# Phase-feature memory attention, then a top-two routed mixture-of-experts feed-forward layer

A Trainium2 kernel in raw Bass, and a series of changes to it. Each change is traced through the code, then its result is given.

The kernel cuts 4 sequences of 1024 tokens into 32 tiles of 128 tokens and runs a memory stage, a dispatch stage, a routed expert stage and a finish stage. In the memory stage TensorE puts phases into `ph`, ScalarE and VectorE turn them into sines and cosines in the four slots of `feat`, GpSimd weighs them, TensorE forms running sums in `nsum`, and VectorE multiplies these by the queries and reduces them. A tile's last row of sums is carried into the tile four later by an accumulating DMA. The dispatch stage works on groups of four tiles: silu, projection, residual, normalisation, choice of experts, and a scatter of rows into a table in DRAM. Every engine has its own instruction stream, and hand-written semaphores whose counts grow by tile or by group order the streams.

## The inputs

The reference program's inputs, by name, type and shape:

~~~text
L0_attn_x: float32 [4, 1024, 128]
L0_attn_W_in: float32 [128, 416]
L0_attn_conv_k: float32 [4, 1, 160]
L0_attn_theta: float32 [1, 1, 32, 4, 8]
L0_attn_decay_slopes: float32 [28]
L0_attn_anchor_slopes: float32 [4]
L0_attn_score_scale: float32 [32]
L0_attn_W_re: float32 [4, 4]
L0_attn_W_im: float32 [4, 4]
L0_attn_norm_scale: float32 [8]
L0_attn_W_out: float32 [128, 128]
L0_ffn_router_w: float32 [8, 128]
L0_ffn_w_fc: float32 [8, 512, 128]
L0_ffn_w_proj: float32 [8, 128, 512]
L0_ffn_shared_fc: float32 [512, 128]
L0_ffn_shared_proj: float32 [128, 512]
~~~

## The kernel

This version passes the check below. Parts that the changes do not touch are left out, as marked.

~~~python
from collections import namedtuple
from contextlib import ExitStack
import concourse.bass as bass
from concourse import mybir
ALU = mybir.AluOpType
ACT = mybir.ActivationFunctionType
AX = mybir.AxisListType
F32 = mybir.dt.float32
F32R = mybir.dt.float32r
I32 = mybir.dt.int32
U32 = mybir.dt.uint32
P = 128
D = 128
B, L = 4, 1024
TPB = L // P
NT = B * TPB
K, H, M, KQ = 32, 4, 8, 4
REP = K // KQ
KH = K * H
HM = H * M
NF = KH * M
TAPS = 4
HALO = TAPS - 1
E, FF = 8, 512
FC = FF // P
NE = E + 1
GT = 4
BLANK = 4
KG = 64
GK = KH // KG
U = 4
NG = NT // GT
NTOK = B * L
SG = NG // 2
NCONST = 22 + GK * M + KG + TAPS * KH
ROWS = 256
FULL = -(-(2 * NTOK - E * (ROWS - 1)) // ROWS)
HALF = (2 * NTOK - FULL * ROWS + E * (P - 1)) // P
TILES = FULL + HALF
REGION = NTOK
TABLE = E * REGION + E * ROWS
RW = D + 2
XR = 3
NOWHERE = 1 << 20
ROUND = 12582912.0
TURN = 6.283185
HALF_PI = 1.5707963267948966
EPS = 1e-5
WARMING = 5
ROOT_SEED = 0x5F375A00
POWERS = (0, 1, 2, 4, 6)
STEPS = 3
MemoryStage = namedtuple("MemoryStage", "sync background scalar gpsimd tensor vector y_done y_last frac_done k_kept q_kept "
                         "prod_done later_in x_tok_in table_set fills")
DispatchStage = namedtuple("DispatchStage", "sync scalar gpsimd tensor vector sent tabled experts_in")
RoutedStage = namedtuple("RoutedStage", "sync scalar gpsimd tensor vector scattered x_kept rel_done banks kept")
FinishStage = namedtuple("FinishStage", "sync scalar tensor vector")
def build(nc, x, x_T, w_mem, w_query, consts, dist, tabs, W_out, router_T, w_up, w_down, out):
    with ExitStack() as c:
        def sb(name, shape, dt=F32):
            return c.enter_context(nc.sbuf_tensor(name, shape, dt))
# ... lines 62 to 74 left out
        table = nc.dram_tensor("table_scratch", (TABLE, RW), F32, kind="Internal").ap()
        pick_dram = nc.dram_tensor("pick_scratch", (2 * NTOK, D), F32, kind="Internal").ap()
# ... lines 77 to 86 left out
        @block.sync
        def _(sp):
            mem.sync(sp)
            mem.background(sp, dis.sync)
# ... lines 91 to 99 left out
        @block.gpsimd
        def _(pool):
            tail, rest = dis.gpsimd(pool)
            mem.gpsimd(pool, tail)
# ... lines 104 to 119 left out
class Setup:
    def __init__(self, nc, c):
        def sb(name, shape, dt=F32):
            return c.enter_context(nc.sbuf_tensor("setup_" + name, shape, dt))
        QK = KQ * HM
# ... lines 125 to 136 left out
class Early:
    def __init__(self, nc, c):
        def sb(name, shape, dt=F32):
            return c.enter_context(nc.sbuf_tensor("dispatch_" + name, shape, dt))
        MOST = REGION // ROWS
# ... lines 142 to 178 left out
def memory(nc, outer, once, x_T, w_mem, w_query, consts_d, dist_d, tabs, W_out, router_T, x,
           x_tok, y_all, ident, tri, rows, w_out, routerT, table):
    with ExitStack() as c:
        def sb(name, shape, dt=F32):
            return c.enter_context(nc.sbuf_tensor("memory_" + name, shape, dt))
        def ps(name, shape):
            return c.enter_context(nc.psum_tensor("memory_" + name, shape, F32))
        def sem(name):
            return outer.enter_context(nc.semaphore("memory_" + name))
# ... lines 188 to 190 left out
        QK = KQ * HM
# ... lines 192 to 220 left out
        halo_set = sem("halo_set")
        ones_set = sem("ones_set")
        dchain = sem("dchain")
        pchain = sem("pchain")
        soft_in = sem("soft_in")
        soft_exp = sem("soft_exp")
        coef_done = sem("coef_done")
        th_made = sem("th_made")
        th_scaled = sem("th_scaled")
        wconv_made = sem("wconv_made")
        wq_made = sem("wq_made")
        z_done = sem("z_done")
        z_read = sem("z_read")
# ... lines 234 to 251 left out
        carry_due = sem("carry_due")
        carried = [sem(f"carried{b}") for b in range(B)]
        sum_done = sem("sum_done")
        prod_done = sem("prod_done")
        rows_kept = sem("rows_kept")
        red_done = sem("red_done")
        y_done = sem("y_done")
        y_last = sem("y_last")
        warmed = sem("warmed")
        blanked = sem("blanked")
        table_set = sem("table_set")
        HL = L // 2
        FILLS = TABLE // (P * BLANK)
        FIRST_FILL = 11
        CHUNKS = ((0, 256), (256, 512), (512, 1024))
        pq_v = pq[:].rearrange("p u c -> p (u c)")
        PART = CHUNKS[0][1]
        PARTS = L // PART
        z_at = [nsum[:, n * 512:n * 512 + HALO + PART] for n in range(PARTS)]
        p_at = (nsum[:, 0:256], pq_v[:, 0:256], pq_v)
        INVERT = {4: 0, 8: 1, 12: 2, 16: 3, 20: 4, 24: 5}
# ... lines 273 to 277 left out
        def sync(s):
# ... lines 279 to 288 left out
            s.dma_start(dist[:, CHUNKS[0][1]:], dist_d[:, CHUNKS[0][1]:]).then_inc(dist_in[1], 16)
            s.dma_start(rows[:], tabs[:, 2 * P:]).then_inc(later_in, 16)
            s.dma_start(w_out[:], W_out).then_inc(later_in, 16)
            s.dma_start(routerT[:], router_T).then_inc(later_in, 16)
        def background(s, weights):
            s.wait_ge(blanked, 1)
# ... lines 295 to 309 left out
        def scalar(act, tail):
            act.dma_start(consts[:], consts_d).then_inc(consts_in, 16)
            def exp_p(n):
                act.wait_ge(lp_ready, n + 1)
                a, e = CHUNKS[n]
                nc.scalar.activation(pT[:, a:e], lp[:, a:e], ACT.Exp).then_inc(p_exp, 1)
# ... lines 316 to 319 left out
            def k_first():
                act.wait_ge(k_done, 1)
                nc.scalar.copy(k_val[:, 0, 0:P], pq_v[:, 0:P]).then_inc(k_kept, 1)
            def k_rest():
                act.wait_ge(k_done, 2)
                nc.scalar.copy(k_val[:, 0, P:], pk[:, P:]).then_inc(k_kept, 1)
# ... lines 326 to 330 left out
            def rounding(i):
                act.wait_ge(ph_done, i + 1)
                if i >= U:
                    act.wait_ge(sum_done, 2 * (i - U) + 2)
                nc.scalar.activation(feat[:, i % U, 0], ph[:], ACT.Copy, bias=ROUND).then_inc(rnd_done, 1)
            def fold(i):
                act.wait_ge(frac_done, i + 1)
                nc.scalar.activation(feat[:, i % U, 1], feat[:, i % U, 0], ACT.Abs).then_inc(abs_done, 1)
            def sine(i):
                nc.scalar.activation(feat[:, i % U, 0], feat[:, i % U, 0], ACT.Sin, scale=TURN)
            def cosine(i):
                act.wait_ge(abs_done, i + 1)
                nc.scalar.activation(feat[:, i % U, 1], feat[:, i % U, 1], ACT.Sin, scale=-TURN, bias=half_pi[:]
                                     ).then_inc(feat_done, 1)
            def last_row(i, h):
                b = i % B
                act.wait_ge(prod_done, 2 * i + 1 + h)
                if i >= B:
                    act.wait_ge(carried[b], 16 * (i // B))
                nc.scalar.copy(last_rows[32 * b:32 * b + 32, h * NF:(h + 1) * NF], nsum[96:P, h * NF:(h + 1) * NF]
                               ).then_inc(rows_kept, 1)
            act.wait_ge(soft_in, 1)
            nc.scalar.activation(sp[:, 1:2], sp[:, 0:1], ACT.Exp).then_inc(soft_exp, 1)
            k_first()
            rounding(0)
            fold(0)
            k_rest()
            exp_p(0)
            nc.scalar.activation(warm[:], half_pi[:], ACT.Sin).then_inc(warmed, 1)
            act.wait_ge(warmed, 1)
            sine(0)
            keep_p(0)
            rounding(1)
            cosine(0)
# ... lines 365 to 393 left out
        def gpsimd(pool, tail):
            n = [0]
            def link(ins):
                n[0] += 1
                ins.then_inc(pchain, 1)
                pool.wait_ge(pchain, n[0])
            pool.wait_ge(consts_in, 16)
            pool.wait_ge(th_scaled, 1)
            nc.gpsimd.tensor_tensor(th_f[:].rearrange("p g (k m) -> p g k m", m=M),
                                    band.unsqueeze(1).unsqueeze(3).broadcast_to([P, GK, KG, M]),
                                    theta4[:].unsqueeze(2).broadcast_to([P, GK, KG, M]), ALU.mult
                                    ).then_inc(th_made, 1)
            pool.wait_ge(coef_done, 1)
            pool.wait_ge(wq_in, 16)
            def by_h(v):
                return v.unsqueeze(1).unsqueeze(3).broadcast_to([P, KQ, H, M])
            def qhm(v):
                return v.rearrange("p (q h m) -> p q h m", q=KQ, h=H)
            re, im = qhm(wq_raw[:, 0]), qhm(wq_raw[:, 1])
            nc.gpsimd.tensor_tensor(qhm(wq[:, 0]), im, by_h(ncoef[:, 0]), ALU.mult)
            nc.gpsimd.tensor_tensor(qhm(wq_t[:, 0]), re, by_h(ncoef[:, 1]), ALU.mult)
            nc.gpsimd.tensor_tensor(qhm(wq[:, 1]), re, by_h(coef[:, 0]), ALU.mult)
            link(nc.gpsimd.tensor_tensor(qhm(wq_t[:, 1]), im, by_h(ncoef[:, 1]), ALU.mult))
            nc.gpsimd.tensor_tensor(wq[:], wq[:], wq_t[:], ALU.add).then_inc(wq_made, 1)
            def weigh(i):
                j, b = i // B, i % B
                pool.wait_ge(feat_done, i + 1)
                pool.wait_ge(p_kept, 1 if j < 2 else 2 if j < 4 else 3)
                pv = p_tok[:, j, b, :].unsqueeze(2).broadcast_to([P, K, HM])
                for h in range(2):
                    v = feat[:, i % U, h].rearrange("p (k c) -> p k c", k=K)
                    nc.gpsimd.tensor_tensor(v, v, pv, ALU.mult).then_inc(wfeat_done, 1)
            def carry(i):
                b = i % B
                pool.wait_ge(wfeat_done, 2 * i + 2)
                pool.wait_ge(rows_kept, 2 * (i - B) + 2)
                nc.gpsimd.sem_inc(carry_due, 1)
                pool.dma_start(feat[0:1, i % U].rearrange("p h c -> p (h c)"), last_rows[32 * b + 31:32 * b + 32, :],
                               accum_op=ALU.add).then_inc(carried[b], 16)
            def scale(j):
                pool.wait_ge(red_done, GT * (j + 1))
                pool.wait_ge(inverted, j + 1)
                nc.gpsimd.tensor_tensor(
                    y_all[:, GT * j:GT * j + GT, :].rearrange("p b (k h) -> p b k h", h=H),
                    y_raw[:, j % 2].rearrange("p b (k h) -> p b k h", h=H),
                    inv_den[:, j].unsqueeze(3).broadcast_to([P, B, K, H]), ALU.mult).then_inc(y_done, 1)
            for i in range(NT):
                weigh(i)
                if i >= B:
                    carry(i)
                tail(i)
                if i % B == 3 and B < i < NT - 1:
                    scale(i // B - 1)
        def tensor(pe, tail):
            def scores(n):
                pe.wait_ge(x_in[min(n, 2)], 16)
                for b in range(B):
# ... lines 451 to 453 left out
            def value(j, t):
                if t == 0:
                    pe.wait_ge(x_in[0 if j < 2 else 1 if j < 4 else 2], 16)
                    pe.wait_ge(k_kept, j + 1)
                ins = nc.tensor.matmul(pk[:], wconv[:, t, :], xT[:, :, j * P + t:j * P + t + P],
                                       start=(t == 0), stop=(t == TAPS - 1))
                if t == TAPS - 1:
                    ins.then_inc(k_done, 1)
# ... lines 462 to 488 left out
            def queries(n):
# ... lines 490 to 493 left out
                elif n in (3, 6):
                    pe.wait_ge(den_kept, n // 3)
                pe.wait_ge(x_in[0 if n < 4 else 1 if n < 8 else 2], 16)
                for u in range(2):
                    j, b = (2 * n + u) // B, (2 * n + u) % B
# ... lines 499 to 501 left out
            def phases(i):
                j, b = i // B, i % B
                if i == 0:
                    pe.wait_ge(k_kept, 1)
                elif i == 1 or b == 0:
                    pe.wait_ge(k_kept, j + 2)
                if i:
                    pe.wait_ge(frac_done, i)
                for g in range(GK):
                    v = slice(g * KG, (g + 1) * KG)
                    last = nc.tensor.matmul(ph[:, g * 512:(g + 1) * 512], k_val[v, j % 2, b * P:(b + 1) * P],
                                            th_f[v, g, :], start=True, stop=True)
                last.then_inc(ph_done, 1)
            def sums(i, halves=(0, 1)):
                b = i % B
                if i >= B:
                    pe.wait_ge(carried[b], 16 * (i // B))
                for h in halves:
                    pe.wait_ge(wfeat_done, 2 * i + 1 + h)
                    if i:
                        pe.wait_ge(prod_done, 2 * i - 1 + h)
                        if i <= NT - B:
                            pe.wait_ge(rows_kept, 2 * i - 1 + h)
                    for q in range(2):
                        o = h * NF + q * 512
                        last = nc.tensor.matmul(nsum[:, o:o + 512], tri[:], feat[:, i % U, h, q * 512:(q + 1) * 512],
                                                start=True, stop=True)
                    last.then_inc(sum_done, 1)
# ... lines 530 to 546 left out
                value(1, t)
            phases(2)
            for i in range(NT):
                j, b = i // B, i % B
                if i == 0:
                    pe.wait_ge(p_kept, 1)
                    pe.wait_ge(z_read, PARTS)
                    sums(0, (0,))
                if i + 3 < NT:
                    phases(i + 3)
                if i == 0:
                    sums(0, (1,))
                if j + 2 < TPB:
                    value(j + 2, b)
                if b % 2 == 1 and i + 3 < NT:
                    queries((i + 1) // 2)
                if i:
                    sums(i)
# ... lines 565 to 571 left out
        def vector(dve, tail):
            n = [0]
            def link(ins):
                n[0] += 1
                ins.then_inc(dchain, 1)
                dve.wait_ge(dchain, n[0])
# ... lines 578 to 582 left out
            n[0] = 1
            nc.vector.memset(blank[:, :, D:D + 1].bitcast(U32), NOWHERE).then_inc(blanked, 1)
            dve.wait_ge(consts_in, 16)
            dve.wait_ge(w_arrived, 16)
# ... lines 587 to 589 left out
            link(nc.vector.tensor_scalar(sp[:, 2:3], slope, -1.0, None, ALU.mult))
            nc.vector.tensor_tensor(sp[:, 0:1], slope, sp[:, 2:3], ALU.min).then_inc(soft_in, 1)
            nc.vector.tensor_scalar(theta4[:].rearrange("p g m -> p (g m)"), theta_c, 0.15915494309189535, None,
                                    ALU.mult).then_inc(th_scaled, 1)
            link(nc.vector.tensor_tensor(coef[:].rearrange("p i h -> p (i h)"), norm8, diag8, ALU.mult))
            nc.vector.tensor_scalar(ncoef[:], coef[:], -1.0, None, ALU.mult).then_inc(coef_done, 1)
            dve.wait_ge(soft_exp, 1)
            ex, zt, z2, acc = sp[:, 1:2], sp[:, 3:4], sp[:, 4:5], sp[:, 5:6]
            link(nc.vector.tensor_scalar(zt, ex, 2.0, None, ALU.add))
            link(nc.vector.reciprocal(z2, zt))
            link(nc.vector.tensor_tensor(zt, z2, ex, ALU.mult))
            link(nc.vector.tensor_tensor(z2, zt, zt, ALU.mult))
            link(nc.vector.tensor_scalar(acc, z2, 1.0 / 17, 1.0 / 15, ALU.mult, ALU.add))
            for k in (13, 11, 9, 7, 5, 3, 1):
                link(nc.vector.tensor_scalar(acc, acc, z2, 1.0 / k, ALU.mult, ALU.add))
            link(nc.vector.tensor_scalar(acc, acc, zt, 2.0, ALU.mult, ALU.mult))
            link(nc.vector.tensor_scalar(sp[:, 6:7], slope, 0.0, None, ALU.max))
            link(nc.vector.tensor_scalar(sp[:, 7:8], acc, sp[:, 6:7], -1.0, ALU.add, ALU.mult))
            def filtered(n):
                dve.wait_ge(z_done, n + 1)
                v = lp[:, n * PART:(n + 1) * PART]
                link(nc.vector.tensor_scalar(v, z_at[n][:, 0:PART], taps[:, 0:1], None, ALU.mult))
                for t in range(1, TAPS):
                    ins = nc.vector.scalar_tensor_tensor(v, z_at[n][:, t:t + PART], taps[:, t:t + 1], v, ALU.mult, ALU.add)
                    if t < TAPS - 1:
                        link(ins)
                ins.then_inc(z_read, 1)
            def decayed(n):
                a, e = CHUNKS[n]
                dve.wait_ge(z_read, e // PART)
                link(nc.vector.tensor_scalar(lp[:, a:e], lp[:, a:e], 20.0, -20.0, ALU.min, ALU.max))
                if n < 2:
                    dve.wait_ge(dist_in[n], 16)
                nc.vector.scalar_tensor_tensor(lp[:, a:e], dist[:, a:e], sp[:, 7:8], lp[:, a:e], ALU.mult, ALU.add
                                               ).then_inc(lp_ready, 1)
            def denominators(h):
                cols = slice(h * HL, (h + 1) * HL)
                dve.wait_ge(p_exp, h + 2)
                if h:
                    dve.wait_ge(den_done, 1)
                nc.vector.tensor_tensor_scan(den[:, cols], one_row[:], pT[:, cols],
                                             den[:, HL - 1:HL] if h else 0.0, ALU.mult, ALU.add).then_inc(den_done, 1)
            def keep_den(h):
                dve.wait_ge(den_turned, h + 1)
                nc.vector.tensor_scalar(inv_den[:, 4 * h:4 * h + 4].rearrange("p j b k -> p (j b k)"), pq_v, 1e-4,
                                        None, ALU.max).then_inc(den_kept, 1)
            def invert(j):
                dve.wait_ge(den_kept, 1 + j // 4)
                v = inv_den[:, j].rearrange("p b k -> p (b k)")
                nc.vector.reciprocal(v, v).then_inc(inverted, 1)
            def q_part(n):
                dve.wait_ge(q_done, n + 1)
                nc.vector.tensor_copy(query[:, n % 2], pq[:]).then_inc(q_kept, 1)
            def fraction(i):
                dve.wait_ge(rnd_done, i + 1)
                v = feat[:, i % U, 0]
                nc.vector.scalar_tensor_tensor(v, v, -ROUND, ph[:], ALU.add, ALU.subtract).then_inc(frac_done, 1)
            def products(i):
                return prod if i <= NT - B else feat[:, (i - 1) % U]
            def read_out(i, halves=(0, 1)):
                j, b = i // B, i % B
                if b % 2 == 0:
                    dve.wait_ge(q_kept, i // 2 + 1)
                if 0 < i <= NT - B:
                    dve.wait_ge(red_done, i)
                for h in halves:
                    dve.wait_ge(sum_done, 2 * i + 1 + h)
                    nv = nsum[:, h * NF:(h + 1) * NF].rearrange("p (q r c) -> p q r c", q=KQ, r=REP)
                    qv = query[:, (i // 2) % 2, i % 2, h * QK:(h + 1) * QK].rearrange("p (q c) -> p q c", q=KQ)
                    nc.vector.tensor_tensor(products(i)[:, h, :].rearrange("p (q r c) -> p q r c", q=KQ, r=REP),
                                            nv, qv.unsqueeze(2).broadcast_to([P, KQ, REP, HM]), ALU.mult
                                            ).then_inc(prod_done, 1)
            def reduce(i):
                j, b = i // B, i % B
                dve.wait_ge(prod_done, 2 * i + 2)
                if b == 0 and j >= 2:
                    dve.wait_ge(y_done, j - 1)
                nc.vector.tensor_reduce(y_raw[:, j % 2, b, :], products(i)[:, 0:2].rearrange("p h (c m) -> p c h m", m=M),
                                        AX.XY, ALU.add).then_inc(red_done, 1)
            def scale_last(j):
                dve.wait_ge(red_done, GT * (j + 1))
                dve.wait_ge(inverted, j + 1)
                nc.vector.tensor_tensor(
                    y_all[:, GT * j:GT * j + GT, :].rearrange("p b (k h) -> p b k h", h=H),
                    y_raw[:, j % 2].rearrange("p b (k h) -> p b k h", h=H),
                    inv_den[:, j].unsqueeze(3).broadcast_to([P, B, K, H]), ALU.mult).then_inc(y_last, 1)
            fraction(0)
            filtered(0)
            decayed(0)
            filtered(1)
            decayed(1)
            filtered(2)
            fraction(1)
            filtered(3)
            fraction(2)
            q_part(0)
            for i in range(NT):
                j, b = i // B, i % B
                if b % 2 == 0 and 0 < i < NT - 2:
                    q_part(i // 2)
                if i == 0:
                    read_out(0, (0,))
                if i + 3 < NT:
                    fraction(i + 3)
                read_out(i, (0, 1) if i else (1,))
                if i in (4, 10):
                    keep_den(i // 10)
                if i < NT - B:
                    reduce(i)
                elif i == NT - B + 1:
                    reduce(i - 1)
                if i == 0:
                    decayed(2)
                if i in (2, 3):
                    denominators(i - 2)
                if i in INVERT:
                    invert(INVERT[i])
                if i == NT - 4:
                    q_part(NT // 2 - 1)
                tail(i)
            return reduce, invert, scale_last
        return MemoryStage(sync=sync, background=background, scalar=scalar, gpsimd=gpsimd, tensor=tensor, vector=vector,
                           y_done=y_done, y_last=y_last, frac_done=frac_done, k_kept=k_kept, q_kept=q_kept, prod_done=prod_done,
                           later_in=later_in, x_tok_in=x_tok_in, table_set=table_set, fills=FILLS)
def dispatch(nc, outer, early, mem, x_tok, y_all, ident, tri, rows, w_out, routerT, w_up, w_down, w1, w2,
             expert, start, table):
    MOST = REGION // ROWS
    LAST_REDUCES = {0: NT - 3, 1: NT - 2, 2: NT - 1}
    with ExitStack() as c:
        def sb(name, shape, dt=F32):
            return outer.enter_context(nc.sbuf_tensor("dispatch_" + name, shape, dt))
        def ps(name):
            return c.enter_context(nc.psum_tensor("dispatch_" + name, [P, GT * P], F32))
        def sem(name):
            return outer.enter_context(nc.semaphore("dispatch_" + name))
# ... lines 725 to 742 left out
        plr = ps("plr")
        pl, pr = plr[:, 0:GT * E], plr[:, GT * E:2 * GT * E + E]
        shared_in = sem("shared_in")
        experts_in = sem("experts_in")
        chain = sem("chain")
        ones_set = sem("ones_set")
        silu_done = sem("silu_done")
        yT_done = sem("yT_done")
        yT_kept = sem("yT_kept")
        proj_done = sem("proj_done")
        var_done = sem("var_done")
        root_done = sem("root_done")
        x1_done = sem("x1_done")
# ... lines 756 to 777 left out
        def group(g):
            return slice(g * GT, (g + 1) * GT)
        def sync(sp, e):
            arrived = shared_in if e == E else experts_in
            sp.dma_start(w1[:, e], w_up[:, e]).then_inc(arrived, 16)
            sp.dma_start(w2[:, e], w_down[:, e]).then_inc(arrived, 16)
        def tensor(pe):
            def turn_y(g):
# ... lines 786 to 788 left out
                else:
                    pe.wait_ge(mem.frac_done, NT)
                for t in range(GT):
                    last = nc.tensor.transpose(pa[:, t * P:(t + 1) * P], y_all[:, g * GT + t, :], ident[:])
                last.then_inc(yT_done, 1)
            def project(g):
# ... lines 795 to 797 left out
                else:
                    pe.wait_ge(mem.later_in, 48)
                for t in range(GT):
                    last = nc.tensor.matmul(pb[:, t * D:(t + 1) * D], syT[:, g % 2, t * P:(t + 1) * P], w_out[:],
# ... lines 802 to 858 left out
            def tail(i):
                if i == NT - 4:
                    turn_y(0)
                    project(0)
                elif i == NT - 3:
                    turn_y(1)
                elif i == NT - 2:
                    turn_x(0)
                    project(1)
                    route(0)
                elif i == NT - 1:
                    pe.wait_ge(ones_set, 1)
                    rank(0)
# ... lines 872 to 910 left out
        def scalar(act):
            def silu(g):
                if g < TPB - 2:
                    act.wait_ge(mem.y_done, g + 1)
                else:
                    act.wait_ge(mem.y_last, g - (TPB - 2) + 1)
                v = y_all[:, group(g), :]
                nc.scalar.activation(v, v, ACT.Silu).then_inc(silu_done, 1)
            def keep_y(g):
                act.wait_ge(yT_done, g + 1)
                if g >= 2:
                    act.wait_ge(proj_done, g - 1)
                nc.scalar.copy(syT[:, g % 2], pa[:]).then_inc(yT_kept, 1)
# ... lines 924 to 931 left out
            def slope(g):
                act.wait_ge(gap_done, g + 1)
                nc.scalar.activation(ratio[:], gap[:], ACT.Tanh, scale=0.5).then_inc(ratio_done, 1)
            def weigh(g):
                act.wait_ge(ratio_done, g + 1)
                nc.scalar.activation(xrow[:, 0, group(g), D + 1], ratio[:], ACT.Copy, scale=0.5, bias=0.5)
                nc.scalar.activation(xrow[:, 1, group(g), D + 1], ratio[:], ACT.Copy, scale=-0.5, bias=0.5
                                     ).then_inc(weight_done, 1)
            def relu(g, q):
                n = g * FC + q
                act.wait_ge(up_done, n + 1)
                if n >= 2:
                    act.wait_ge(hid_done, n - 1)
                nc.scalar.activation(srel[:, q % 2, :], sph[q % 2][:], ACT.Relu).then_inc(rel_done, 1)
            def square(g, q):
                act.wait_ge(rel_done, g * FC + q + 1)
                if g >= 2:
                    act.wait_ge(down_done, g - 1)
                nc.scalar.activation(shid[:, g % 2, q, :], srel[:, q % 2, :], ACT.Square).then_inc(hid_done, 1)
            def tail(i):
                if i in (12, 20):
                    silu(i // 8 - 1)
                if i == NT - 4:
                    keep_y(0)
                if i == NT - 3:
                    for g in range(2, NG - 2):
                        silu(g)
                    nc.scalar.copy(tri_r[:], tri[:])
                    nc.scalar.activation(ones_r[:], tri[:], ACT.Copy, bias=1.0, scale=0.0).then_inc(ones_set, 1)
                    keep_y(1)
            def rest():
                keep_x(0)
                second_row(0)
                slope(0)
                weigh(0)
                keep_y(2)
                for g in range(NG):
                    if 0 < g < NG - 1:
                        keep_x(g + 1)
                    relu(g, 0)
                    square(g, 0)
                    if 0 < g < NG - 1:
                        second_row(g + 1)
                    relu(g, 1)
                    if g == 0:
                        keep_x(1)
                    square(g, 1)
                    if g == 0:
                        second_row(1)
                    if 0 < g < NG - 1:
                        slope(g + 1)
                        weigh(g + 1)
                    relu(g, 2)
                    square(g, 2)
                    if g == 0:
                        slope(1)
                        weigh(1)
                    relu(g, 3)
                    square(g, 3)
                    if g in (2, 3):
                        silu(g + 4)
                    if g + 3 < NG:
                        keep_y(g + 3)
            return tail, rest
        def gpsimd(pool):
            def inverse_root(g):
                pool.wait_ge(var_done, g + 1)
                nc.gpsimd.tensor_tensor(root[:], var[:], minus_half[:], ALU.pow).then_inc(root_done, 1)
            def scatter(g):
                pool.wait_ge(row_done, g + 1)
                pool.wait_ge(weight_done, g + 1)
                pool.wait_ge(slot_done, g + 1)
                if g == 0:
                    pool.wait_ge(mem.table_set, 16 * mem.fills)
                for n in range(g * GT, (g + 1) * GT):
                    for r in range(2):
                        if n == g * GT + 2 and r == 1 and g + 2 in POWERS:
                            inverse_root(g + 2)
                        nc.gpsimd.indirect_dma_start(
                            out=table, in_=xrow[:, r, n, :], in_offset=None,
                            out_offset=bass.IndirectOffsetOnAxis(ap=slot[:, r, n:n + 1], axis=0)
                        ).then_inc(sent[r], 16)
            def tail(i):
                if i >= NT - 2:
                    inverse_root(i - (NT - 2))
            def rest():
                for g in range(NG):
                    scatter(g)
            return tail, rest
        def vector(dve):
            cnt = [0]
            def link(ins):
                cnt[0] += 1
                ins.then_inc(chain, 1)
                dve.wait_ge(chain, cnt[0])
            def constants():
                dve.wait_ge(mem.later_in, 48)
                nc.vector.memset(minus_half[:], -0.5)
                nc.vector.tensor_scalar(seen[:].rearrange("p s e -> p (s e)"), rows[:, 0:2 * E], 0.0, None, ALU.mult
                                        ).then_inc(seen_done, 1)
                nc.vector.tensor_scalar(off[:], iota8, float(REGION), -1.0, ALU.mult, ALU.add)
                nc.vector.tensor_scalar(steps[:, 0], rows[:, 0:MOST], float(ROWS), float(ROWS), ALU.mult, ALU.add)
                nc.vector.tensor_scalar(steps[:, 1], rows[:, 0:MOST], float(P), None, ALU.mult)
                nc.vector.memset(one8[:], 1.0)
                link(nc.vector.memset(used[:], 0.0))
            def tokens():
                for r in range(2):
                    last = nc.vector.tensor_scalar(xrow[:, r, :, D:D + 1].bitcast(U32), token.unsqueeze(2),
                                                   float(r * NTOK), None, ALU.add)
                link(last)
            def residual(g):
                dve.wait_ge(proj_done, g + 1)
                if g:
                    dve.wait_ge(x1_done, g)
                else:
                    dve.wait_ge(mem.x_tok_in, 16 * B)
                link(nc.vector.tensor_tensor(res[:].rearrange("p t c -> p (t c)"), pb[:],
                                             x_tok[:, group(g), :].rearrange("p t c -> p (t c)"), ALU.add))
                for t in range(GT):
                    last = nc.vector.bn_stats(stats[:, t, :], res[:, t, :])
                link(last)
                for t in range(GT):
                    last = nc.vector.bn_aggr(mv[:, t, :], stats[:, t, :])
                link(last)
                nc.vector.tensor_scalar(var[:], mv[:, :, 1], EPS, None, ALU.add).then_inc(var_done, 1)
            def normalise(g):
                dve.wait_ge(var_done, g + 1)
                if g in POWERS:
                    dve.wait_ge(root_done, POWERS.index(g) + 1)
                else:
                    link(nc.vector.tensor_scalar(bits[:], var[:].bitcast(I32), 1, None, ALU.logical_shift_right))
                    link(nc.vector.tensor_scalar(root[:].bitcast(I32), bits[:], -1.0, float(ROOT_SEED), ALU.mult, ALU.add))
                for n in range(1 if g in POWERS else STEPS):
                    link(nc.vector.tensor_tensor(newton[:, 0], var[:], root[:], ALU.mult))
                    link(nc.vector.scalar_tensor_tensor(newton[:, 1], newton[:, 0], -0.5, root[:], ALU.mult, ALU.mult))
                    link(nc.vector.scalar_tensor_tensor(root[:], newton[:, 1], 1.5, root[:], ALU.add, ALU.mult))
                for t in range(GT):
                    last = nc.vector.tensor_scalar(xrow[:, 0, g * GT + t, 0:D], res[:, t, :], mv[:, t, 0:1],
                                                   root[:, t:t + 1], ALU.subtract, ALU.mult)
                last.then_inc(x1_done, 1)
# ... lines 1072 to 1101 left out
            def add_shared(g):
                dve.wait_ge(down_done, g + 1)
                nc.vector.tensor_tensor(y_all[:, group(g), :], spo[:].rearrange("p (t c) -> p t c", c=D),
                                        xrow[:, 0, group(g), 0:D], ALU.add).then_inc(added, 1)
            def table_of_tiles():
                dve.wait_ge(total_done, 1)
                n_e = pr[:, GT * E:]
                link(nc.vector.tensor_tensor(fills[:], n_e.unsqueeze(2).broadcast_to([P, E, MOST]),
                                             steps[:, 0].unsqueeze(1).broadcast_to([P, E, MOST]), ALU.is_ge))
                link(nc.vector.tensor_reduce(whole[:, 0], fills[:], AX.X, ALU.add))
                link(nc.vector.tensor_tensor_scan(whole[:, 1], one8[:], whole[:, 0], 0.0, ALU.mult, ALU.add))
                link(nc.vector.tensor_scalar(stride[:], whole[:, 0], float(-ROWS), float(REGION), ALU.mult, ALU.add))
                link(nc.vector.tensor_tensor(past[:], rows[:, 0:FULL].unsqueeze(2).broadcast_to([P, FULL, E]),
                                             whole[:, 1].unsqueeze(1).broadcast_to([P, FULL, E]), ALU.is_ge))
                link(nc.vector.tensor_reduce(owner[:], past[:], AX.X, ALU.add))
                link(nc.vector.tensor_tensor(past[:], past[:], stride[:].unsqueeze(1).broadcast_to([P, FULL, E]),
                                             ALU.mult))
                link(nc.vector.tensor_reduce(moved[:], past[:], AX.X, ALU.add))
                nc.vector.tensor_scalar(expert[:, 0:FULL], owner[0:1, :], float(E - 1), None, ALU.min)
                nc.vector.scalar_tensor_tensor(start[:, 0:FULL], rows[0:1, 0:FULL], float(ROWS), moved[0:1, :], ALU.mult,
                                               ALU.add).then_inc(tabled, 1)
# ... lines 1123 to 1147 left out
                nc.vector.scalar_tensor_tensor(start[:, FULL:], rows[0:1, 0:n], float(P), moved[0:1, 0:n], ALU.mult,
                                               ALU.add).then_inc(tabled, 1)
            def tail(i):
                if i == 0:
                    constants()
                elif i == NT - 4:
                    tokens()
                    residual(0)
                elif i == NT - 3:
                    normalise(0)
                elif i == NT - 2:
                    residual(1)
                    choose(0)
            def rest(reduce, invert, scale_last):
                place(0)
                count(0)
                normalise(1)
                for g in range(NG):
                    if g >= 2:
                        add_shared(g - 2)
                    if g + 2 < NG:
                        residual(g + 2)
                    if g + 1 < NG:
                        choose(g + 1)
                    if g + 2 < NG:
                        normalise(g + 2)
                    if g + 1 < NG:
                        place(g + 1)
                        count(g + 1)
                    else:
                        table_of_tiles()
                    if g in LAST_REDUCES:
                        reduce(LAST_REDUCES[g])
                    if g == 0:
                        invert(TPB - 2)
                        scale_last(TPB - 2)
                    elif g == 2:
                        invert(TPB - 1)
                        scale_last(TPB - 1)
                add_shared(NG - 2)
                table_of_halves()
                add_shared(NG - 1)
            return tail, rest
        return DispatchStage(sync=sync, scalar=scalar, gpsimd=gpsimd, tensor=tensor, vector=vector,
                             sent=sent, tabled=tabled, experts_in=experts_in)
def routed(nc, outer, dis, ident, w1, w2, expert, start, table, pick_dram):
    HALVES = ROWS // P
    U = 4
    XU = 8
    with ExitStack() as c:
        def sb(name, shape, dt=F32):
            return c.enter_context(nc.sbuf_tensor("routed_" + name, shape, dt))
        def ps(name, shape):
            return c.enter_context(nc.psum_tensor("routed_" + name, shape, F32))
        def sem(name):
            return outer.enter_context(nc.semaphore("routed_" + name))
# ... lines 1204 to 1371 left out
def finish(nc, outer, rou, ident, y_all, eps, warm, pick_dram, out):
    with ExitStack() as c:
        def sb(name, shape, dt=F32):
            return c.enter_context(nc.sbuf_tensor("finish_" + name, shape, dt))
        def sem(name):
            return outer.enter_context(nc.semaphore("finish_" + name))
        PARTS = [(g, range(GT)) for g in range(NG - 1)] + [(NG - 1, range(0, 2)), (NG - 1, range(2, GT))]
        BY_DVE = (0, NG - 1, NG)
# ... lines 1380 to 1386 left out
        both = [c.enter_context(nc.psum_tensor(f"finish_both{g}", [P, GT * D], F32)) for g in range(NG)]
# ... lines 1388 to 1455 left out
            def normalise(g, half):
                if half == 0:
                    act.wait_ge(shift_done, g + 1)
                for t in (2 * half, 2 * half + 1):
                    last = nc.scalar.activation(xo[:, g, t, :], both[g][:, t * D:(t + 1) * D], ACT.Identity,
                                                bias=shift[:, g, t:t + 1], scale=rstd[:, g, t:t + 1])
                if half == 1:
                    last.then_inc(act_done, 1)
# ... lines 1464 to 1484 left out
            def invert(n):
                g, ts = PARTS[n]
                v = slice(ts.start, ts.stop)
                dve.wait_ge(std_done, n + 1)
                dve.wait_ge(var_done, n + 1)
                nc.vector.reciprocal(rstd[:, g, v], std[:, g, v]).then_inc(rstd_done, 1)
                dve.wait_ge(rstd_done, n + 1)
                nc.vector.scalar_tensor_tensor(shift[:, g, v], mv[:, g, v, 0], -1.0, rstd[:, g, v], ALU.mult, ALU.mult
                                               ).then_inc(shift_done, 1)
            def normalise(n):
                g, ts = PARTS[n]
                for t in ts:
                    last = nc.vector.tensor_scalar(xo[:, g, t, :], bank(n)[:, t * D:(t + 1) * D], mv[:, g, t, 0:1],
                                                   rstd[:, g, t:t + 1], ALU.subtract, ALU.mult)
                last.then_inc(dve_done, 1)
# ... lines 1500 to 1507 left out
def kernel(**inputs):
# ... lines 1509 to 1513 left out
    def flat(name):
        return np.asarray(inputs["L0_attn_" + name], np.float32)
# ... lines 1516 to 1519 left out
    consts[:, 0] = np.tile(np.concatenate([flat("decay_slopes"), flat("anchor_slopes")]), B)
    consts[:, 1] = np.tile(flat("score_scale"), B)
    consts[:, 2:6] = np.tile(conv[:, KH:KH + K].T, (B, 1))
# ... lines 1523 to 1525 left out
    consts[:, 22:38] = np.tile(flat("theta").reshape(GK, KG, M).transpose(1, 0, 2).reshape(KG, GK * M), (2, 1))
    consts[:, 38:102] = np.tile(np.eye(KG), (2, 1))
# ... lines 1528 to 1550 left out
    args = [nc.dram_tensor(n, a.shape, mb.dt.float32, kind="ExternalInput").ap() for n, a in arrays.items()]
    out = nc.dram_tensor("out", (B, L, D), mb.dt.float32, kind="ExternalOutput").ap()
# ... lines 1553 to 1556 left out
~~~

## The check

Each version is built for the chip and then run in the instruction-level simulator with its race detector on. The run must end, and the outputs must be finite and agree with the reference within bounds. A version can fail by a data race (a PSUM bank conflict among them), a semaphore race, a deadlock, NaN or inf, wrong values, a read of memory that it has not written, or a refusal by the build. The simulator fills memory that was never written with NaN and refuses most reads of bytes that still belong to an earlier tile.

## Change 1, to the kernel above

This one passes the check and is taken as given; a later change starts from it.

~~~diff
--- before.py
+++ after.py
@@ -224,6 +224,8 @@
         pchain = sem("pchain")
         soft_in = sem("soft_in")
         soft_exp = sem("soft_exp")
+        soft_inv = sem("soft_inv")
+        soft_done = sem("soft_done")
         coef_done = sem("coef_done")
         th_made = sem("th_made")
         th_scaled = sem("th_scaled")
@@ -337,7 +339,7 @@
                 act.wait_ge(frac_done, i + 1)
                 nc.scalar.activation(feat[:, i % U, 1], feat[:, i % U, 0], ACT.Abs).then_inc(abs_done, 1)
             def sine(i):
-                nc.scalar.activation(feat[:, i % U, 0], feat[:, i % U, 0], ACT.Sin, scale=TURN)
+                nc.scalar.activation(feat[:, i % U, 0], feat[:, i % U, 0], ACT.Sin, scale=TURN).then_inc(feat_done, 1)
             def cosine(i):
                 act.wait_ge(abs_done, i + 1)
                 nc.scalar.activation(feat[:, i % U, 1], feat[:, i % U, 1], ACT.Sin, scale=-TURN, bias=half_pi[:]
@@ -354,8 +356,8 @@
             k_first()
             rounding(0)
             fold(0)
+            exp_p(0)
             k_rest()
-            exp_p(0)
             nc.scalar.activation(warm[:], half_pi[:], ACT.Sin).then_inc(warmed, 1)
             act.wait_ge(warmed, 1)
             sine(0)
@@ -403,6 +405,15 @@
                                     band.unsqueeze(1).unsqueeze(3).broadcast_to([P, GK, KG, M]),
                                     theta4[:].unsqueeze(2).broadcast_to([P, GK, KG, M]), ALU.mult
                                     ).then_inc(th_made, 1)
+            ex, zt, z2, acc = sp[:, 1:2], sp[:, 3:4], sp[:, 4:5], sp[:, 5:6]
+            pool.wait_ge(soft_inv, 1)
+            link(nc.gpsimd.tensor_tensor(zt, z2, ex, ALU.mult))
+            link(nc.gpsimd.tensor_tensor(z2, zt, zt, ALU.mult))
+            link(nc.gpsimd.tensor_scalar(acc, z2, 1.0 / 17, 1.0 / 15, ALU.mult, ALU.add))
+            for k in (13, 11, 9, 7, 5, 3, 1):
+                link(nc.gpsimd.tensor_scalar(acc, acc, z2, 1.0 / k, ALU.mult, ALU.add))
+            link(nc.gpsimd.tensor_scalar(acc, acc, zt, 2.0, ALU.mult, ALU.mult))
+            nc.gpsimd.tensor_scalar(sp[:, 7:8], acc, sp[:, 6:7], -1.0, ALU.add, ALU.mult).then_inc(soft_done, 1)
             pool.wait_ge(coef_done, 1)
             pool.wait_ge(wq_in, 16)
             def by_h(v):
@@ -417,10 +428,10 @@
             nc.gpsimd.tensor_tensor(wq[:], wq[:], wq_t[:], ALU.add).then_inc(wq_made, 1)
             def weigh(i):
                 j, b = i // B, i % B
-                pool.wait_ge(feat_done, i + 1)
                 pool.wait_ge(p_kept, 1 if j < 2 else 2 if j < 4 else 3)
                 pv = p_tok[:, j, b, :].unsqueeze(2).broadcast_to([P, K, HM])
                 for h in range(2):
+                    pool.wait_ge(feat_done, 2 * i + 1 + h)
                     v = feat[:, i % U, h].rearrange("p (k c) -> p k c", k=K)
                     nc.gpsimd.tensor_tensor(v, v, pv, ALU.mult).then_inc(wfeat_done, 1)
             def carry(i):
@@ -550,11 +561,12 @@
                 j, b = i // B, i % B
                 if i == 0:
                     pe.wait_ge(p_kept, 1)
-                    pe.wait_ge(z_read, PARTS)
+                    pe.wait_ge(z_read, 2)
                     sums(0, (0,))
                 if i + 3 < NT:
                     phases(i + 3)
                 if i == 0:
+                    pe.wait_ge(z_read, PARTS)
                     sums(0, (1,))
                 if j + 2 < TPB:
                     value(j + 2, b)
@@ -594,17 +606,9 @@
             link(nc.vector.tensor_tensor(coef[:].rearrange("p i h -> p (i h)"), norm8, diag8, ALU.mult))
             nc.vector.tensor_scalar(ncoef[:], coef[:], -1.0, None, ALU.mult).then_inc(coef_done, 1)
             dve.wait_ge(soft_exp, 1)
-            ex, zt, z2, acc = sp[:, 1:2], sp[:, 3:4], sp[:, 4:5], sp[:, 5:6]
-            link(nc.vector.tensor_scalar(zt, ex, 2.0, None, ALU.add))
-            link(nc.vector.reciprocal(z2, zt))
-            link(nc.vector.tensor_tensor(zt, z2, ex, ALU.mult))
-            link(nc.vector.tensor_tensor(z2, zt, zt, ALU.mult))
-            link(nc.vector.tensor_scalar(acc, z2, 1.0 / 17, 1.0 / 15, ALU.mult, ALU.add))
-            for k in (13, 11, 9, 7, 5, 3, 1):
-                link(nc.vector.tensor_scalar(acc, acc, z2, 1.0 / k, ALU.mult, ALU.add))
-            link(nc.vector.tensor_scalar(acc, acc, zt, 2.0, ALU.mult, ALU.mult))
-            link(nc.vector.tensor_scalar(sp[:, 6:7], slope, 0.0, None, ALU.max))
-            link(nc.vector.tensor_scalar(sp[:, 7:8], acc, sp[:, 6:7], -1.0, ALU.add, ALU.mult))
+            link(nc.vector.tensor_scalar(sp[:, 3:4], sp[:, 1:2], 2.0, None, ALU.add))
+            nc.vector.tensor_scalar(sp[:, 6:7], slope, 0.0, None, ALU.max)
+            nc.vector.reciprocal(sp[:, 4:5], sp[:, 3:4]).then_inc(soft_inv, 1)
             def filtered(n):
                 dve.wait_ge(z_done, n + 1)
                 v = lp[:, n * PART:(n + 1) * PART]
@@ -620,6 +624,8 @@
                 link(nc.vector.tensor_scalar(lp[:, a:e], lp[:, a:e], 20.0, -20.0, ALU.min, ALU.max))
                 if n < 2:
                     dve.wait_ge(dist_in[n], 16)
+                if n == 0:
+                    dve.wait_ge(soft_done, 1)
                 nc.vector.scalar_tensor_tensor(lp[:, a:e], dist[:, a:e], sp[:, 7:8], lp[:, a:e], ALU.mult, ALU.add
                                                ).then_inc(lp_ready, 1)
             def denominators(h):
@@ -673,22 +679,25 @@
                     y_all[:, GT * j:GT * j + GT, :].rearrange("p b (k h) -> p b k h", h=H),
                     y_raw[:, j % 2].rearrange("p b (k h) -> p b k h", h=H),
                     inv_den[:, j].unsqueeze(3).broadcast_to([P, B, K, H]), ALU.mult).then_inc(y_last, 1)
+            filtered(0)
             fraction(0)
-            filtered(0)
             decayed(0)
             filtered(1)
             decayed(1)
             filtered(2)
             fraction(1)
             filtered(3)
+            q_part(0)
             fraction(2)
-            q_part(0)
             for i in range(NT):
                 j, b = i // B, i % B
                 if b % 2 == 0 and 0 < i < NT - 2:
                     q_part(i // 2)
                 if i == 0:
                     read_out(0, (0,))
+                if i == 2:
+                    denominators(0)
+                    denominators(1)
                 if i + 3 < NT:
                     fraction(i + 3)
                 read_out(i, (0, 1) if i else (1,))
@@ -700,8 +709,6 @@
                     reduce(i - 1)
                 if i == 0:
                     decayed(2)
-                if i in (2, 3):
-                    denominators(i - 2)
                 if i in INVERT:
                     invert(INVERT[i])
                 if i == NT - 4:
~~~

## Change 2, to the kernel above

~~~diff
--- before.py
+++ after.py
@@ -48,7 +48,7 @@
 EPS = 1e-5
 WARMING = 5
 ROOT_SEED = 0x5F375A00
-POWERS = (0, 1, 2, 4, 6)
+POWERS = (0, 1, 2)
 STEPS = 3
 MemoryStage = namedtuple("MemoryStage", "sync background scalar gpsimd tensor vector y_done y_last frac_done k_kept q_kept "
                          "prod_done later_in x_tok_in table_set fills")
@@ -224,6 +224,8 @@
         pchain = sem("pchain")
         soft_in = sem("soft_in")
         soft_exp = sem("soft_exp")
+        soft_inv = sem("soft_inv")
+        soft_done = sem("soft_done")
         coef_done = sem("coef_done")
         th_made = sem("th_made")
         th_scaled = sem("th_scaled")
@@ -255,6 +257,7 @@
         prod_done = sem("prod_done")
         rows_kept = sem("rows_kept")
         red_done = sem("red_done")
+        halves_added = sem("halves_added")
         y_done = sem("y_done")
         y_last = sem("y_last")
         warmed = sem("warmed")
~~~

The change shortens `POWERS` to groups 0, 1 and 2 and declares the semaphores `soft_inv`, `soft_done` and `halves_added`. Two things are to be checked: whether the calls of `inverse_root` still raise `root_done` to each count that `normalise` waits for, and whether the `ROOT_SEED` path with `STEPS` iterations gives groups 4 and 6 a correct `root`, with `var` and `root` free of other users.

`inverse_root` is now called three times: `inverse_root(i - (NT - 2))` at the last two tiles serves groups 0 and 1, and `scatter(0)` serves group 2, because `g + 2 in POWERS` is true only for g = 0. `root_done` thus ends at 3. `normalise` waits for `POWERS.index(g) + 1`, which is 1, 2 and 3 for those groups, so every wait has its increment and none asks for 4 or 5.

Groups 4 and 6 take the branch that groups 3, 5 and 7 already take. The shift and the multiply-add with `ROOT_SEED` give a first `root` within 4 percent. Each round forms (1.5 - 0.5·var·root²)·root, Newton's step, which takes an error e to about 1.5·e², so `STEPS` = 3 rounds end below fp32 resolution.

Each of those instructions is passed to `link`. `residual(g)` rewrites `var` only after `x1_done` at g, when `normalise(g - 1)` has finished with `var` and `root`. GpSimd last touches either in `inverse_root(2)`, over at `root_done` 3. No printed line of this version waits on or raises the three new semaphores.

Verdict: it passes the check.

Result: the version passed the check.

## Change 3, on top of change 1

~~~diff
--- before.py
+++ after.py
@@ -561,7 +561,7 @@
                 j, b = i // B, i % B
                 if i == 0:
                     pe.wait_ge(p_kept, 1)
-                    pe.wait_ge(z_read, 2)
+                    pe.wait_ge(z_read, PARTS)
                     sums(0, (0,))
                 if i + 3 < NT:
                     phases(i + 3)
~~~

The change makes the tensor queue wait for `z_read` at `PARTS`, where it waited for 2, before `sums(0, (0,))`. Two things are to be checked: whether all `PARTS` calls of `filtered` can finish without any tensor instruction queued behind that wait, and whether every read of `z_at` is over before either half of `sums(0)` writes the same `nsum` columns.

`filtered` raises `z_read` once per call, and `filtered(3)` stands in the vector queue ahead of `q_part(0)` and `fraction(2)`. The version it starts from already waits for `PARTS` = 4 before `sums(0, (1,))`; only `sums(0, (0,))` and `phases(3)` lie between the two waits. These raise `sum_done` and `ph_done`, never `z_done`, so the scores for all four calls are queued ahead of both waits. The results of `sums(0, (0,))` and `phases(3)` are first needed by `read_out(0, (0,))` and, through `rounding(3)`, by `fraction(3)`, both behind `filtered(3)`. `phases(2)`, ahead of the loop, waits for `frac_done` at 2, so `fraction(1)` is over too. `filtered(3)` therefore finishes without the held instructions.

`z_at[n]` spans 259 columns from `n * 512`. `sums(0)` writes columns 0 to 1023 for h = 0 and 1024 to 2047 for h = 1. Each `filtered` links its first three instructions, and the fourth carries the increment, so a count of 4 means all sixteen reads are done before either half writes. The wait left before `sums(0, (1,))` is then already met.

Verdict: it passes the check.

Result: the version passed the check.

## Change 4, to the kernel above

~~~diff
--- before.py
+++ after.py
@@ -417,10 +417,10 @@
             nc.gpsimd.tensor_tensor(wq[:], wq[:], wq_t[:], ALU.add).then_inc(wq_made, 1)
             def weigh(i):
                 j, b = i // B, i % B
-                pool.wait_ge(feat_done, i + 1)
                 pool.wait_ge(p_kept, 1 if j < 2 else 2 if j < 4 else 3)
                 pv = p_tok[:, j, b, :].unsqueeze(2).broadcast_to([P, K, HM])
                 for h in range(2):
+                    pool.wait_ge(feat_done, 2 * i + 1 + h)
                     v = feat[:, i % U, h].rearrange("p (k c) -> p k c", k=K)
                     nc.gpsimd.tensor_tensor(v, v, pv, ALU.mult).then_inc(wfeat_done, 1)
             def carry(i):
~~~

The change replaces the single wait of `weigh` on `feat_done` at `i + 1` with a wait before each half at `2 * i + 1 + h`. Two things are to be checked: whether the scalar queue can raise `feat_done` to each such count without first waiting on work behind that `weigh`, and whether each count implies that `feat[:, i % U, h]` holds its finished sine or cosine.

`cosine` carries `then_inc(feat_done, 1)` and `sine` carries none, so a count of `2 * i + 1 + h` means `cosine(2 * i + h)`. The second half of `weigh(2)` asks for 6, which is `cosine(5)`. Held there, it leaves `wfeat_done` at 5. The second half of `sums(2)` waits for 6, that of `read_out(2)` waits for `sum_done` at 6, and `last_row(2, 1)` waits for `prod_done` at 6 on the scalar queue that owes `cosine(5)`.

With `last_row(2, 1)` queued ahead of `cosine(5)`, this is a closed circle through all four engines. With the opposite order the circle closes at tile 3 at the latest. There the second half of `weigh(3)` asks for 8, `cosine(7)`; `rounding(7)` must first refill that slot after `sum_done` at 8; `sums(3)` gives that only after `wfeat_done` at 8, from the same `weigh(3)`. Both orders deadlock.

As for contents, `2 * i + 1 + h` is never below `i + 1`, the count the kernel above requires before either half. No half is read unfinished; the wait is too strong.

Verdict: it deadlocks.

Result: the version deadlocked.

~~~text
DeadlockException: Deadlock detected!
simulate(): machine quiescent with 11 timeline(s) still parked — deadlock:
  Core 0: DVE waits for PE, PE waits for PL, PL waits for ACT, ACT waits for DVE.
  Core 0: DVE is stuck at I-5184 (TensorTensor, kernel.py:659): memory_sum_done (Sem147) is 5 and must be >= 6. PE I-3146 (Matmult, kernel.py:527) would add 1, but comes 2 instructions after I-3144, where PE is stuck; 58 more instructions would add to it.
  Core 0: PE is stuck at I-3144 (EventSemaphore, just before kernel.py:527): memory_wfeat_done (Sem141) is 5 and must be >= 6. PL I-2273 (TensorTensor, kernel.py:425) would add 1, but PL is stuck at it; 58 more instructions would add to it.
[cut]
~~~
